# A change to a kernel

A Trainium2 kernel in raw Bass. Each change is traced through the code before it is run; then its result is given, and at the end why.

## The inputs

From the reference program:

~~~python
kernel_name = 'mk_perceiver_d1_seqx_r4_5b818a'
~~~

The reference program's inputs, by name, type and shape:

~~~text
x: float32 [2, 256, 256]
ctx_1024: float32 [2, 4096, 256]
L0_xattn_w_q: float32 [256, 1024]
L0_xattn_w_k: float32 [256, 1024]
L0_xattn_w_v: float32 [256, 1024]
L0_xattn_w_o: float32 [1024, 256]
L0_attn_wq: float32 [256, 256]
L0_attn_wk: float32 [256, 256]
L0_attn_wv: float32 [256, 256]
L0_attn_wo: float32 [256, 256]
L0_ffn_Wg: float32 [256, 8]
L0_ffn_bg: float32 [8]
L0_ffn_W1: float32 [8, 256, 256]
L0_ffn_b1: float32 [8, 256]
L0_ffn_W2: float32 [8, 256, 256]
L0_ffn_b2: float32 [8, 256]
~~~

## The kernel

This version passes the check below. Parts that the changes do not touch are left out, as marked.

~~~python
import math
from contextlib import ExitStack
import concourse.bass as bass
from concourse import mybir
FP32 = mybir.dt.float32
FP16 = mybir.dt.float16
BF16 = mybir.dt.bfloat16
ALU = mybir.AluOpType
ACT = mybir.ActivationFunctionType
AX = mybir.AxisListType
P = 128
B, TQ, TK, D = 2, 256, 4096, 256
T = B * TQ
NT = T // P
NC = D // P
# ... lines 16 to 24 stand in the diff
WS = 16.0
XSCALE = XD ** -0.5 / WS
MS = 256.0
SH, SD = 16, 16
E, F = 8, 256
EPS = 1e-5
ES = 256.0
IQ = 11
DV = 7
TC = 9
PLACED = TC + 13
LN = 9
SCORE_BANKS = ((0, 1), (3, 4))
ACC = 2
FREE = 3
PK = 4
PV = 5
MX = 6
SIDE = 7
# ... lines 44 to 50 stand in the diff
TURN_IN = {3: 0, 4: 1, 5: 2, 6: 3}
VARIANCE_IN, ROOT_IN, NORMALISED_IN, XT_IN = 3, 4, 5, 7
OUT_AT, NORM_AT, OT_AT, Y_AT = 4, 5, 6, 9
BY_ACT = (0, 2, 3)
ZERO_AT = 5
PLACE_AT = {4: None, 8: 0, 11: 1, 14: 2, 17: 3, 20: 4, 23: 5}
W1_IN = {0: 0, 2: 1, 4: 2, 6: 3}
VALUES_AT = {0: (1, (0,)), 1: (1, (1,)), 2: (2, (0, 1)), 3: (3, (0, 1)), 4: (4, (0, 1)), 6: (5, (0, 1)),
             8: (6, (0, 1)), 10: (7, (0, 1))}
INVERSES_AT = {1: (0, 1, 2, 3), 2: (4, 5, 6, 7), 3: (8, 9, 10)}
PLACED_AT = {6: 0, 7: 1, 8: 2, 9: 3}
UNIT_AT = {10 + u: u for u in range(16)}
HIGH_AT = {22: 4, 24: 5, 26: 6, 28: 7}
LOW_AT = {23: 4, 25: 5, 27: 6, 29: 7}
OUT_BANKS = ((6, 7), (4, 5))
XN_BANKS, GATE_BANKS, BEST_BANKS, SUM_BANKS = (2, 4), (3, 5), (3, 7), (0, 6)
HIDDEN_BANK = 1
MASK_BANKS = (3, 3) + (3, 7) * (E - 1)
LAST = E * NC
BEHIND = 3
AVERAGE_AFTER = {4: (0, None), 6: (1, 0), 8: (2, 1), 9: (3, 2), 10: (None, 3)}
TURN_AFTER, PROJECT_AFTER, NORMALISE_AFTER = 13, 15, 11
TURN_OUT_AT, PROJECT_AT, TURN_XN_AT, LOGITS_AT = 3, 5, 10, 12
TURNED_AT, RESIDUAL_AT, NORMAL_AT, PARTS_AT, GATES_AT = 3, 6, 9, 10, 13
ROW_BANKS = (4, 5, 7)
PLACE_BANKS = (((4, 7), (4, 7)), ((4, 5), (6, 7)))
UNIT_BANKS = ((6, 3), (0, 2))
NU = 2 * KCH
NP = 8
NX = 4
NV = 4
OW = XD + XD + 2
AW = XD + 2
PSHIFT = 6.0 * math.log(2.0) / XSCALE
def perceiver(nc, x, ctx, wq, wk, wv, wo, aq, ak, av, ao, gw, gb, w1, b1, w2, b2, out):
# ... lines 86 to 88 left out
    def sem(name):
        return stack.enter_context(nc.semaphore(name))
    with stack:
# ... lines 92 to 101 left out
        v_sb = sb("v_sb", [P, NV, CS, 2, OW], FP16)
# ... lines 103 to 131 left out
        last_raw = sb("last_raw", [P, CS, D])
# ... lines 133 to 139 left out
        nat = spare[:, :].bitcast(FP16).rearrange("p (n i w) -> p n i w", n=NAT, i=2)
# ... lines 141 to 155 left out
        raw32 = last_raw[:, :, :].rearrange("p t c -> p (t c)")
# ... lines 157 to 159 left out
        halves = k32[:, 4096:8192].rearrange("p (k s w) -> p s k w", k=2, s=2)
        ratio = [k32[:, 0:2048].rearrange("p (k w) -> p k w", k=2),
                 k32[:, 2048:4096].rearrange("p (k w) -> p k w", k=2),
                 halves[:, 0, :, :],
                 lo32[:, 4096:6144].rearrange("p (k w) -> p k w", k=2),
                 v32[:, 0:2048].rearrange("p (k w) -> p k w", k=2),
                 halves[:, 1, :, :],
                 lo32[:, 6144:8192].rearrange("p (k w) -> p k w", k=2),
                 hi32[:, 0:2048].rearrange("p (k w) -> p k w", k=2)]
        root = [halves[:, 1, :, :]] + [m.rearrange("p (k w) -> p k w", k=2)
# ... lines 170 to 177 left out
        vx = s32[:, 0:2048].rearrange("p (t h d) -> p t h d", t=NT, h=SH)
        orec = sb("orec", [P, B, 2, SH])
        sel = sb("sel", [P, 2, P])
        head_rows = sb("head_rows", [P, 4])
        gather = sb("gather", [P, 240])
        vecs = sb("vecs", [P, 3])
        rvec = sb("rvec", [P, 10])
        ones1 = sb("ones1", [1, P])
        rank = sb("rank", [P, NT, E])
        gw_sb = sb("gw_sb", [P, NC, E])
        gb_sb = sb("gb_sb", [1, E])
        b1_T = sb("b1_T", [P, E * NC])
        lg = sb("lg", [P, NT, E])
        ge = sb("ge", [P, NT, E])
        best = sb("best", [P, NT, E])
        sel_b = sb("sel_b", [E, E, P], BF16)
        gs = sb("gs", [P, 4, NT])
        best_T = p32[0:E, 0:T]
        best_b = p32[0:E, T:T + T // 2].bitcast(BF16)
        b2_sb = o_raw[0:E, :]
        b1_raw = o_norm[0:E * NC, 0:P]
        s_const = sem("s_const")
        s_x = sem("s_x")
        s_ctx = [sem(f"s_ctx{i}") for i in range(KCH)]
        s_raw = [sem(f"s_raw{i}") for i in range(KCH)]
        s_wqk = [sem("s_wqk0"), sem("s_wqk1")]
        s_wv = [sem("s_wv0"), sem("s_wv1")]
        s_wo = [sem("s_wo0"), sem("s_wo1")]
        s_ln = sem("s_ln")
        s_sd = sem("s_sd")
        s_xt = sem("s_xt")
        s_xc = sem("s_xc")
        s_th = sem("s_th")
        s_tl = sem("s_tl")
# ... lines 212 to 217 stand in the diff
        s_wvl = sem("s_wvl")
        s_q = sem("s_q")
        s_k = sem("s_k")
        s_v = sem("s_v")
        s_mx = sem("s_mx")
        s_mt = sem("s_mt")
        s_sc = sem("s_sc")
        s_pv = sem("s_pv")
        s_qh = sem("s_qh")
        s_kh = sem("s_kh")
        s_vc = sem("s_vc")
        s_mr = sem("s_mr")
        s_exp = sem("s_exp")
        s_ql = sem("s_ql")
        s_kl = sem("s_kl")
        s_red = sem("s_red")
        s_mn = sem("s_mn")
        s_mz = sem("s_mz")
        s_hi = sem("s_hi")
        s_ah = sem("s_ah")
        s_lo = sem("s_lo")
        s_vl = sem("s_vl")
        s_or = sem("s_or")
        s_rs = sem("s_rs")
        s_on = sem("s_on")
        s_tt = sem("s_tt")
        s_te = sem("s_te")
        s_yx = sem("s_yx")
        s_ya = sem("s_ya")
        s_aw = sem("s_aw")
        s_ew = sem("s_ew")
        s_eh = sem("s_eh")
        s_el = sem("s_el")
        s_xl = sem("s_xl")
# ... lines 252 to 268 left out
        s_nm = sem("s_nm")
        s_qx = sem("s_qx")
        s_lx = sem("s_lx")
        s_sl = sem("s_sl")
        s_iq = sem("s_iq")
        s_pl = sem("s_pl")
        s_pq = sem("s_pq")
        s_pk = sem("s_pk")
        s_vp = sem("s_vp")
        s_vx = sem("s_vx")
        s_dd = sem("s_dd")
        s_rt = sem("s_rt")
        s_r2 = sem("s_r2")
        s_ra = sem("s_ra")
        s_lg = sem("s_lg")
        s_wt = sem("s_wt")
        s_o = sem("s_o")
        s_oe = sem("s_oe")
        s_ot = sem("s_ot")
        s_on2 = sem("s_on2")
        s_gl = sem("s_gl")
        s_g = sem("s_g")
        s_ge = sem("s_ge")
        s_bt = sem("s_bt")
        s_bc = sem("s_bc")
        s_h = sem("s_h")
        s_hg = sem("s_hg")
        s_hm = sem("s_hm")
        s_dv = sem("s_dv")
        def at_least(eng, semaphore, count):
            if not (isinstance(count, int) and count <= 0):
                eng.wait_ge(semaphore, count)
        def raw_parts(i):
            b, u = divmod(i, KCH)
            if b == 0:
# ... lines 304 to 316 stand in the diff
            else:
# ... lines 318 to 333 stand in the diff
            return g // 4 * len(BY_ACT) + BY_ACT.index(g % 4) + 1
        def score_bank(n, pair, h):
            return SCORE_BANKS[pair % 2 if more_after(n) else 0][h]
        def more_after(n):
            return n < STEPS - 1
        def out_bank(n):
            return {STEPS - 2: FREE, STEPS - 3: SIDE}.get(n, PV)
        def row_bank(i, b):
            return ROW_BANKS[i % len(ROW_BANKS)] if b else PV
        def square_of(i, b):
            if b == 0 and i >= 4:
                return raw32[:, (i - 4) * TQ:(i - 3) * TQ]
            return square[:, i % 2 if b else i, :]
        def root_of(gg):
            return root[gg if gg < 4 else 1 + (gg - 4) % 3]
        def head_part(gg, kt, heads):
            return ratio[gg][:, kt, heads.start * TQ:heads.stop * TQ]
        def attn_units():
            return [(((b * 4 + g) * 2 + kt) * 2 + jj, b * 4 + g, b, g, kt, jj) for b in range(B)
                    for g in range(4) for kt in range(2) for jj in range(2)]
        def tail_sp(sp):
            sp.dma_start(gw_sb[:, :, :], gw.rearrange("(c p) e -> p c e", p=P)).then_inc(s_small, 16)
            sp.dma_start(gb_sb[:, :], gb.rearrange("(a e) -> a e", a=1)).then_inc(s_small, 16)
            sp.wait_ge(s_yx, STEPS)
            sp.dma_start(b1_raw[:, :], b1.rearrange("e (i p) -> (e i) p", p=P)).then_inc(s_small, 16)
            sp.dma_start(b2_sb[:, :], b2).then_inc(s_small, 16)
            for b in range(B):
                sp.wait_ge(s_x1, B + b + 1)
                sp.dma_start(out.rearrange("b (t p) c -> b p t c", p=P)[b, :, :, :],
                             x_sb[:, 2 * b:2 * b + 2, :]).then_inc(s_out, 16)
            sp.wait_ge(s_out, B * 16)
        def tail_constants(pool):
            for i, tile in enumerate((sel[:, :, :], sel_b[:, :, :], gather[:, :])):
                nc.gpsimd.memset(tile, 0.0).then_inc(s_tc, 1)
                pool.wait_ge(s_tc, i + 1)
# ... lines 369 to 396 left out
        def place_product(pool, product):
            parts = ((0, 0), (0, 1), (1, 0), (0, 2), (1, 1), (2, 0))[product]
            for w, part in enumerate(parts):
# ... lines 400 to 709 left out
        def root_of_variance(act, i, tiles):
            act.wait_ge(s_ln, LN * i + 3)
            nc.scalar.activation(rstd[:, tiles], var[:, tiles], ACT.Sqrt).then_inc(s_sd, 1)
        def expert_quarter(k):
            parts = (w1_p, w2_p)[k // 4]
            experts = slice(k % 4 * (E // 4), (k % 4 + 1) * (E // 4))
            return [w_raw[:, k % 4 * 1024:(k % 4 + 1) * 1024]] + \
                [parts[:, i, experts, :, :].rearrange("p e c n -> p (e c n)") for i in range(2)]
        def split_experts_high(act, k):
# ... lines 719 to 723 left out
            raw, high, _ = expert_quarter(k)
            nc.scalar.activation(high, raw, ACT.Copy, scale=ES).then_inc(s_eh, 1)
        def split_experts_low(dve, k):
            dve.wait_ge(s_eh, k + 1)
            raw, high, low = expert_quarter(k)
            nc.vector.scalar_tensor_tensor(low, raw, ES, high, ALU.mult, ALU.subtract) \
# ... lines 730 to 867 left out
        def row_vectors(dve):
# ... lines 869 to 884 left out
            sign, value, first, temp = (rvec[:, i:i + 1] for i in range(6, 10))
            nc.vector.tensor_tensor(first, r0, r1, ALU.add)
# ... lines 887 to 950 left out
        def tail_dve(dve, variance, normalised):
# ... lines 952 to 1010 left out
            def shifted_logits(b):
                tiles = slice(2 * b, 2 * b + 2)
                dve.wait_ge(s_gl, b + 1)
                logits = ps[:, GATE_BANKS[b], 2 * b * E:(2 * b + 2) * E].rearrange("p (t e) -> p t e", e=E)
                link(b, 1, nc.vector.tensor_reduce(gs[:, 0, tiles], logits, AX.X, ALU.max))
                nc.vector.tensor_tensor(lg[:, tiles, :], logits, per_token(gs[:, 0, tiles]), ALU.subtract) \
                    .then_inc(s_g, 1)
            def first_best(b):
                tiles = slice(2 * b, 2 * b + 2)
                tt, reduce = nc.vector.tensor_tensor, nc.vector.tensor_reduce
                dve.wait_ge(s_ge, b + 1)
                link(b, 3, reduce(gs[:, 1, tiles], ge[:, tiles, :], AX.X, ALU.add))
                link(b, 4, nc.vector.reciprocal(gs[:, 1, tiles], gs[:, 1, tiles]))
                link(b, 5, tt(lg[:, tiles, :], ge[:, tiles, :], per_token(gs[:, 1, tiles]), ALU.mult))
                link(b, 6, reduce(gs[:, 2, tiles], lg[:, tiles, :], AX.X, ALU.max))
                link(b, 7, tt(best[:, tiles, :], lg[:, tiles, :], per_token(gs[:, 2, tiles]), ALU.is_equal))
                dve.wait_ge(s_tc, TC)
                link(b, 8, tt(best[:, tiles, :], best[:, tiles, :], rank[:, tiles, :], ALU.mult))
                link(b, 9, reduce(gs[:, 3, tiles], best[:, tiles, :], AX.X, ALU.max))
                tt(best[:, tiles, :], best[:, tiles, :], per_token(gs[:, 3, tiles]), ALU.is_equal) \
# ... lines 1031 to 1047 left out
            first_best(0)
            for gg in range(4, 8):
                take_average(gg)
            normalise(1)
            for k in range(B * LAST):
                if k == RESIDUAL_AT:
                    residual(1)
                    variance(4, slice(2, NT))
                if k == NORMAL_AT:
                    normalised(4, slice(2, NT))
                if k == PARTS_AT:
                    take_normalised(1)
                if k == GATES_AT:
                    shifted_logits(1)
                if k == LAST:
                    first_best(1)
                if k == LAST + 4:
                    add_experts(0)
                masked(k)
            add_experts(1)
        block = stack.enter_context(nc.Block())
        @block.sync
        def _(sp):
            wqk_cols = [w.rearrange("(c p) n -> p c n", p=P) for w in (wq, wk)]
            wv_cols = wv.rearrange("(c p) n -> p c n", p=P)
            def load_wqk(par, hp):
                for i, w in enumerate(wqk_cols):
                    sp.dma_start(wqk_raw[:, par, i, :, :], w[:, :, bass.ds(hp * P, P)]) \
                        .then_inc(s_wqk[par], 16)
            def load_wv(par, hp):
                sp.dma_start(wv_raw[:, par, :, :], wv_cols[:, :, bass.ds(hp * P, P)]) \
                    .then_inc(s_wv[par], 16)
            def load_wo(par, hp):
                sp.dma_start(wo_raw[:, par, :], wo[bass.ds(hp * P, P), :]).then_inc(s_wo[par], 16)
            sp.dma_start(x_sb[:, :, :], x.rearrange("b (t p) c -> p (b t) c", p=P)).then_inc(s_x, 16)
# ... lines 1083 to 1089 stand in the diff
                    first = 4 * (u % 2) + 2 * i
# ... lines 1091 to 1102 stand in the diff
            for u in range(1, KCH + 1):
                if u < KCH:
                    turn_context(u, 0)
                turn_context(u - 1, 1)
                if u - 1 in (3, 5):
                    load_context((u - 4) // 2)
            for u in range(2, KCH):
                load_context(u)
                if u in (3, 5):
                    turn_context(KCH + u // 4, 0)
                    turn_context(KCH + u // 4, 1)
            def load_experts(w):
                sp.dma_start(w_raw.rearrange("p (m n) -> p m n", n=F),
                             w.rearrange("e (c p) n -> p (e c) n", p=P)).then_inc(s_ew, 16)
            def step(n):
                par, (hp, b) = n % 2, ORDER[n]
                if n + 2 < STEPS:
                    sp.wait_ge(s_q, n + 1)
                    sp.wait_ge(s_wkl, n + 1)
                    load_wqk(par, ORDER[n + 2][0])
                if more_after(n):
                    at_least(sp, s_wvl, n)
                    load_wv(1 - par, ORDER[n + 1][0])
                at_least(sp, s_yx, n - 1)
                load_wo(par, hp)
                if n == DONE0:
                    sp.wait_ge(s_v, DONE0 * KCH)
                    for i, w in enumerate((aq, ak, av, ao)):
                        sp.dma_start(a_raw[:, i, :, :], w.rearrange("(t p) n -> p t n", p=P)) \
                            .then_inc(s_aw, 16)
                    load_experts(w1)
                if not more_after(n):
                    sp.wait_ge(s_el, 4)
# ... lines 1136 to 1145 stand in the diff
            def transposes_x():
                pe.wait_ge(s_ln, LN)
                for c in range(NC):
                    for t in range(NT):
                        mm = pe.transpose(ps[:, MX + c, t * P:(t + 1) * P],
                                          xn[:, t, c * P:(c + 1) * P], ident[:, :])
                    mm.then_inc(s_xt, 1)
            def project_q(n, par, b):
                at_least(pe, s_vl, (n - 2) * KCH + Q_IN + 1)
                pe.wait_ge(s_wqk[par], load_count(n, par, 32))
                for c in range(NC):
                    mm = pe.matmul(ps[:, PV if n else MX, 0:TQ], wqk_raw[:, par, 0, c, :],
                                   xnT[:, c, b * TQ:(b + 1) * TQ],
                                   start=(c == 0), stop=(c == NC - 1))
                mm.then_inc(s_q, 1)
# ... lines 1161 to 1167 stand in the diff
                for c in range(NC):
                    for i, (w, y) in enumerate(((wk_hi, ctx_hi), (wk_hi, ctx_lo), (wk_lo, ctx_hi))):
                        mm = pe.matmul(ps[:, bank, :], w[:, par, c, :], y[:, b, j, c, :],
                                       start=(c == 0 and i == 0), stop=(c == 1 and i == 2))
                mm.then_inc(s_k, 1)
            def project_first_k(j, part):
                keys, bank = slice(512 * j, 512 * (j + 1)), (PV, PK)[j % 2]
                if part == 0:
                    at_least(pe, s_kl, j - 1)
                    if j == 0:
                        pe.wait_ge(s_wkl, 1)
                    pe.wait_ge(s_dh[j], 16)
                    for w in (wk_hi, wk_lo):
                        for c in range(NC):
                            pe.matmul(ps[:, bank, :], w[:, 0, c, :], ctx_hi[:, 0, j, c, :],
                                      start=(w is wk_hi and c == 0), stop=False)
                    return
                pe.wait_ge(s_dl[j], 16)
                for c in range(NC):
                    mm = pe.matmul(ps[:, bank, :], wk_hi[:, 0, c, :], ctx_lo[:, 0, j, c, :],
                                   start=False, stop=(c == NC - 1))
                mm.then_inc(s_k, 1)
            def subtract_high(j):
                pe.wait_ge(s_kh, j + 1)
                pe.matmul(ps[:, (PV, PK)[j % 2], :], minus[:, :], k_p[:, 0, 0, 512 * j:512 * (j + 1)],
                          start=False, stop=True, skip_group_check=True).then_inc(s_kn, 1)
            def project_v(j, n, par, b, bank, halves=(0, 1)):
                if j == 0 and 0 in halves:
                    pe.wait_ge(s_wvl, n + 1)
                for t in [2 * half + i for half in halves for i in range(2)]:
                    toks = slice(t * P, (t + 1) * P)
                    k = 0
                    for c in range(NC):
                        for y, w in ((ctx_hi, wv_hi), (ctx_hi, wv_lo), (ctx_lo, wv_hi)):
# ... lines 1202 to 1204 left out
                if 1 in halves:
# ... lines 1206 to 1299 left out
            def pv(g, s, n):
# ... lines 1301 to 1303 left out
                if s % CS == 0:
                    pe.wait_ge(s_vl, n * KCH + s // CS + 1)
                for h in range(2):
                    for t in range(2):
                        queries, at = slice(t * P, (t + 1) * P), (2 * h + t) * AW
                        value = v_sb[:, s // CS % NV, s % CS, h, :]
# ... lines 1310 to 1318 left out
            def pv_before(n, q, slots):
                for s in slots:
                    g = (n * PERIODS + q - 1) * 4 + s
                    if g >= 0:
                        pv(g, g % SLOTS, g // SLOTS)
            def step(n):
                par, b, first = n % 2, ORDER[n][1], n == 0
                for q in range(PERIODS):
                    at_least(pe, s_exp, 4 * (n * PERIODS + q))
# ... lines 1328 to 1338 left out
                    if m < STEPS:
                        pe.wait_ge(s_red, (n + 1) * NU + 2 * q + 2)
                        project_k(j, m, m % 2, ORDER[m][1], MX)
                    else:
                        pe.wait_ge(s_red, (n + 1) * NU + 2 * q + 2)
                        project_v(0, n + 1, 1 - par, ORDER[n + 1][1], MX)
# ... lines 1345 to 1347 left out
                    if q == PERIODS - 1:
# ... lines 1349 to 1358 left out
                    if q == Q_IN and n + 2 < STEPS:
                        project_q(n + 2, par, ORDER[n + 2][1])
# ... lines 1361 to 1367 left out
            def last_step(n):
                par, b = n % 2, ORDER[n][1]
# ... lines 1370 to 1374 left out
                    if s == OT_AT:
                        turn_output(n - 1)
                    if s == Y_AT:
                        project_o(n - 1, 1 - par)
                    if s in PLACED_AT:
                        place_rows(pe, 0, PLACED_AT[s])
                    if s in UNIT_AT:
                        m, gg, _, i, kt, jj = units[UNIT_AT[s]]
                        distances(pe, m, 0, i, kt, jj)
                for pair in range(PAIRS_A_STEP):
                    pe.wait_ge(s_exp, 2 * (n * PAIRS_A_STEP + pair))
                    if pair == 0:
                        scores_begin(n)
                    shifts(n, (pair,))
                    scores(n, pair, par)
                    beside(2 * pair)
                    q, half = divmod(pair, 2)
                    if pair in VALUES_AT:
                        j, parts = VALUES_AT[pair]
                        values_bank_free(n, j)
                        project_v(j, n, par, b, PV, parts)
                    pv_before(n, q, (2 * half, 2 * half + 1))
                    beside(2 * pair + 1)
            pe.wait_ge(s_const, 3)
            transposes_x()
            project_first_k(0, 0)
            pe.wait_ge(s_xc, NC)
            project_q(0, 0, 0)
            project_first_k(0, 1)
            pe.wait_ge(s_const, 5)
            for j in range(KCH):
                if j + 1 < KCH:
                    for part in range(2):
                        project_first_k(j + 1, part)
                subtract_high(j)
# ... lines 1410 to 1418 stand in the diff
            last_step(STEPS - 1)
            for s in range(SLOTS - 4, SLOTS):
                pv((STEPS - 1) * SLOTS + s, s, STEPS - 1)
            tail_pe(pe, lambda: turn_output(STEPS - 1), lambda: project_o(STEPS - 1, 1))
        @block.scalar
        def _(act):
            def split_k(n, par):
                act.wait_ge(s_wqk[par], load_count(n, par, 32))
                at_least(act, s_k, (n - 1) * KCH)
                nc.scalar.activation(wk_hi[:, par, :, :], wqk_raw[:, par, 1, :, :], ACT.Copy,
                                     scale=WS).then_inc(s_wkh, 1)
            def split_v(n, par):
                act.wait_ge(s_wv[par], load_count(n, par, 16))
                at_least(act, s_v, (n - 1) * KCH)
                nc.scalar.activation(wv_hi[:, par, :, :], wv_raw[:, par, :, :], ACT.Copy,
                                     scale=WS).then_inc(s_wvh, 1)
            def take_q(n):
                act.wait_ge(s_q, n + 1)
                nc.scalar.activation(q_hi[:, n % 3, :], ps[:, PV if n else MX, 0:TQ], ACT.Copy) \
                    .then_inc(s_qh, 1)
            def take_k(j, n, par, bank):
                act.wait_ge(s_k, n * KCH + j + 1)
                nc.scalar.activation(k_p[:, par, 0, 512 * j:512 * (j + 1)], ps[:, bank, :], ACT.Copy) \
                    .then_inc(s_kh, 1)
            def take_v(j, n, bank):
                act.wait_ge(s_v, n * KCH + j + 1)
                at_least(act, s_pv, n * SLOTS + CS * (j - NV + 1))
                nc.scalar.activation(v_sb[:, j % NV, :, :, XD:2 * XD],
                                     ps[:, bank, :].rearrange("p (t h d) -> p t h d", t=CS, h=2),
                                     ACT.Copy).then_inc(s_vc, 1)
            def take_turned_output(n):
                act.wait_ge(s_tt, n + 1)
                at_least(act, s_yx, n)
                nc.scalar.activation(o_turn[:, :], ps[:, out_bank(n), 0:TQ], ACT.Copy).then_inc(s_te, 1)
            def take_max(n):
                act.wait_ge(s_mt, n + 1)
                nc.scalar.activation(m_row[:, n % 2, :], ps[:, SIDE, 0:TQ], ACT.Copy, scale=1.0 / MS) \
                    .then_inc(s_mr, 1)
            def take_low_k(j):
                act.wait_ge(s_kn, j + 1)
                nc.scalar.activation(k_p[:, 0, 1, 512 * j:512 * (j + 1)], ps[:, (PV, PK)[j % 2], :], ACT.Copy) \
                    .then_inc(s_kl, 1)
            def exponentials(n, pair, heads):
                done = n * PAIRS_A_STEP + pair
                act.wait_ge(s_sc, done + 1)
                at_least(act, s_lo, 2 * done - NX + 2)
                for h in heads:
                    s = 2 * pair % NX
                    nc.scalar.activation(p_raw[:, s:s + 2, h, :],
                                         ps[:, score_bank(n, pair, h), :].rearrange("p (k q) -> p k q", k=2),
                                         ACT.Exp, scale=XSCALE).then_inc(s_exp, 1)
            def high(n, s):
                g = n * SLOTS + s
                act.wait_ge(s_exp, 2 * (g // 2) + 2)
                at_least(act, s_pv, g - NP + 1)
                nc.scalar.activation(p_hi[:, s % NP, :, :], p_raw[:, s % NX, :, :], ACT.Copy) \
                    .then_inc(s_ah, 1)
            def step(n):
# ... lines 1477 to 1482 stand in the diff
                    exponentials(n, 2 * q + 1, (1,))
                    if q == SPLIT_V_IN:
                        split_v(n + 1, 1 - par)
                    if q == SPLIT_K_IN and n + 2 < STEPS:
                        split_k(n + 2, par)
                    take_v(q, n, PV)
                    high(n, s + 2)
                    m, j = divmod((n + 1) * KCH + q + 1, KCH)
                    if m < STEPS:
                        take_k(j, m, m % 2, MX)
                    else:
                        take_v(0, n + 1, MX)
                    if n == DONE0 and q in TURN_IN:
                        take_turned(act, TURN_IN[q])
# ... lines 1497 to 1504 stand in the diff
                        take_q(n + 2)
                    if n == DONE0 and q == ROOT_IN:
                        root_of_variance(act, 1, slice(0, 2))
                    if n == DONE0 and q == XT_IN:
                        take_batch(act, 0)
                    if n == DONE0 + 1:
                        if q in W1_IN:
                            split_experts_high(act, W1_IN[q])
                        squares(act, q, 0)
                        rows(act, q, 0)
            def last_step(n):
                def beside(s):
                    if s == OT_AT:
                        take_turned_output(n - 1)
                    if s in HIGH_AT:
                        split_experts_high(act, HIGH_AT[s])
                    if s in PLACED_AT:
                        take_placed(act, 0, PLACED_AT[s])
                for pair in range(PAIRS_A_STEP):
                    exponentials(n, pair, (0, 1))
                    beside(2 * pair)
                    q, half = divmod(pair, 2)
                    high(n, 2 * pair)
                    if pair in VALUES_AT and 1 in VALUES_AT[pair][1]:
                        take_v(VALUES_AT[pair][0], n, PV)
                    if half == 1:
                        high(n, 2 * pair + 1)
                    beside(2 * pair + 1)
            chunks = ctx.rearrange("b (n p t) c -> b n p t c", p=P, t=8)
            for u in range(KCH):
                tiles = slice(4 * (u % 2), 4 * (u % 2) + 4)
                act.dma_start(stage[u // 4][:, u // 2 % 2, tiles, :], chunks[0, u // 2, :, tiles, :]) \
                    .then_inc(s_ctx[u], 16)
            root_of_variance(act, 0, slice(0, NT))
            split_k(0, 0)
            split_context_high(act, 0)
            split_context_high(act, 1)
# ... lines 1542 to 1544 left out
            split_context_high(act, 2)
            take_q(0)
            split_context_high(act, 3)
            for j in range(KCH):
                take_k(j, 0, 0, (PV, PK)[j % 2])
                if j >= 1:
                    take_low_k(j - 1)
                if j + LEAD < KCH:
                    split_context_high(act, j + LEAD)
# ... lines 1554 to 1557 left out
                if j in (5, 6):
                    split_context_high(act, KCH + j - 5)
            take_low_k(KCH - 1)
            take_q(1)
            take_k(0, 1, 1, PK)
# ... lines 1563 to 1568 left out
        def _(dve):
# ... lines 1570 to 1572 left out
            def variance(i, tiles):
                for t in range(NT)[tiles]:
                    last = nc.vector.bn_stats(stats[:, t, :], x_sb[:, t, :])
                ln_link(last, LN * i + 1)
                for t in range(NT)[tiles]:
                    last = nc.vector.bn_aggr(mv[:, t, :], stats[:, t, :])
                ln_link(last, LN * i + 2)
                nc.vector.tensor_scalar(var[:, tiles], mv[:, tiles, 1], EPS, None, ALU.add) \
                    .then_inc(s_ln, 1)
            def normalised(i, tiles):
                v, r, nw = var[:, tiles], rstd[:, tiles], newton[:, tiles]
# ... lines 1584 to 1590 left out
                for t in range(NT)[tiles]:
                    last = nc.vector.tensor_scalar(xn[:, t, :], x_sb[:, t, :], mv[:, t, 0:1],
                                                   rstd[:, t:t + 1], ALU.subtract, ALU.mult)
                last.then_inc(s_ln, 1)
            def layernorm(i, tiles):
                variance(i, tiles)
                normalised(i, tiles)
            def low_part(lo, raw, hi):
                return nc.vector.scalar_tensor_tensor(
                    lo.rearrange("p c n -> p (c n)"), raw.rearrange("p c n -> p (c n)"), WS,
# ... lines 1601 to 1633 left out
            def take_v(j, n, bank):
                dve.wait_ge(s_vc, n * KCH + j + 1)
                chunk = v_sb[:, j % NV, :, :, :]
                nc.vector.tensor_tensor(chunk[:, :, :, 0:XD],
                                        ps[:, bank, :].rearrange("p (t h d) -> p t h d", t=CS, h=2),
                                        chunk[:, :, :, XD:2 * XD], ALU.subtract).then_inc(s_vl, 1)
            def split_p(g, s):
                dve.wait_ge(s_exp, 2 * (g // 2) + 2)
                at_least(dve, s_pv, g - NP + 1)
                nc.vector.tensor_copy(p_hi[:, s % NP, :, :].rearrange("p h q -> p (h q)"),
                                      p_raw[:, s % NX, :, :].rearrange("p h q -> p (h q)")) \
                    .then_inc(s_hi, 1)
            def take_output(n, g):
                dve.wait_ge(s_pv, g + 1)
                at_least(dve, s_on, n)
                nc.vector.tensor_copy(o_acc[:, :, :, :].rearrange("p h t n -> p (h t n)"),
                                      ps[:, ACC, 0:4 * AW]).then_inc(s_or, 1)
            def normalise(n):
                dve.wait_ge(s_or, n + 1)
                nc.vector.reciprocal(o_rcp[:, :, :], o_acc[:, :, :, XD]).then_inc(s_rs, 1)
                dve.wait_ge(s_rs, n + 1)
                at_least(dve, s_tt, n)
                nc.vector.tensor_tensor(
                    o_norm[:, :].rearrange("p (t h d) -> p h t d", h=2, t=2),
                    o_acc[:, :, :, 0:XD], o_rcp[:, :, :].unsqueeze(3).to_broadcast([P, 2, 2, XD]),
                    ALU.mult) \
                    .then_inc(s_on, 1)
            def add_output(n, b):
                dve.wait_ge(s_yx, n + 1)
                at_least(dve, s_ya, n)
                rows = x_sb[:, 2 * b:2 * b + 2, :].rearrange("p t c -> p (t c)")
                nc.vector.tensor_tensor(rows, rows, ps[:, out_bank(n), :], ALU.add) \
                    .then_inc(s_ya, 1)
            def step(n):
# ... lines 1668 to 1673 stand in the diff
                    if q == PERIODS - 1:
                        take_max(n + 1)
                    if q == OT_IN and not first:
                        normalise(n - 1)
                    split_p(n * SLOTS + 4 * q + 1, 4 * q + 1)
                    if q == SPLIT_V_IN:
                        split_v(n + 1, 1 - par)
                    if q == SPLIT_K_IN and n + 2 < STEPS:
                        split_k(n + 2, par)
                    take_v(q, n, PV)
                    m, j = divmod((n + 1) * KCH + q + 1, KCH)
                    if m < STEPS:
# ... lines 1686 to 1693 stand in the diff
                        add_output(n - 1, ORDER[n - 1][1])
                    if q == Q_IN and n + 2 < STEPS:
                        take_q(n + 2)
                    if first and q == Q_IN:
                        dve.wait_ge(s_const, 4)
                        row_vectors(dve)
                    if n == DONE0 and q == VARIANCE_IN:
                        dve.wait_ge(s_ya, DONE0)
                        variance(1, slice(0, 2))
                    if n == DONE0 and q == NORMALISED_IN:
                        normalised(1, slice(0, 2))
                    if n == DONE0 + 1 and q in W1_IN:
                        split_experts_low(dve, W1_IN[q])
            def last_step(n):
                units = attn_units()
                def beside(s):
                    if s == OUT_AT:
                        take_output(n - 1, n * SLOTS - 1)
                    if s == NORM_AT:
                        normalise(n - 1)
                    if s == Y_AT:
                        add_output(n - 1, ORDER[n - 1][1])
                    if s == 0:
                        low_rows(dve, 7, 0)
                    for k in INVERSES_AT.get(s, ()):
                        inverses(dve, 0, k)
                    if s in LOW_AT:
                        split_experts_low(dve, LOW_AT[s])
                    if s in PLACED_AT:
                        take_placed_keys(dve, 0, PLACED_AT[s])
                    if s in UNIT_AT:
                        m, gg, _, i, kt, jj = units[UNIT_AT[s]]
                        ratios(dve, m, gg, 0, kt, jj)
                for pair in range(PAIRS_A_STEP):
                    beside(2 * pair)
                    q, half = divmod(pair, 2)
                    if half == 0:
# ... lines 1731 to 1753 left out
            take_k(0, 1, 1, PK)
# ... lines 1755 to 1763 left out
        def _(pool):
# ... lines 1765 to 1774 left out
            for i in range(KCH + EARLY):
                split_context_low(pool, nc.gpsimd, i)
# ... lines 1777 to 1819 left out
~~~

## The check

Each version is built for the chip and then run in the instruction-level simulator with its race detector on. The run must end, and the outputs must be finite and agree with the reference within bounds. A version can fail by a data race, a semaphore race, a deadlock, NaN or inf, wrong values, a read of memory that it has not written, or a refusal by the build. The simulator fills memory that was never written with NaN and refuses most reads of bytes that still belong to an earlier tile. The race detector takes semaphore waits and drains, with what follows from them, as order. Queue order serves between TensorE's matmuls and transposes, except in the row-tile case below; on another engine it does not order a compute instruction's write after an earlier compute instruction's read, whatever the distance. It also counts as data races, when nothing orders them, two engines on one PSUM bank and 32-partition quadrant, reads included; two matmuls from different row tiles of one tiling mode into one bank and quadrant; and two Pool instructions in which different Q7 cores both read or both write the same 16 partitions, the cores being counted from each operand's start partition. A wait on an engine's compute instruction covers its earlier compute instructions. Most reads of SBUF or PSUM bytes last written under another tensor's name are refused, padding included.

## Change 1, to the kernel above

~~~diff
--- before.py
+++ after.py
@@ -16,9 +16,10 @@
 XH, XD = 16, 64
 HP = XH // 2
 STEPS = HP * B
-ORDER = tuple((i // 2, i % 2) for i in range(STEPS - 6)) + tuple(
+ORDER = ((0, 0), (1, 0), (0, 1), (1, 1)) + tuple((i // 2, i % 2) for i in range(4, STEPS - 6)) + tuple(
     (hp, b) for b in range(B) for hp in range(HP - 3, HP))
 DONE0 = STEPS - 3
+FIRST1 = 2
 SLOTS = TK // P
 KCH = TK // 512
 CS = 512 // P
@@ -44,7 +45,7 @@
 PERIODS = SLOTS // 4
 PAIRS_A_STEP = SLOTS // 2
 EARLY = 2
-SPLIT_AT = {q: q + EARLY for q in range(KCH - EARLY)}
+SPLIT_AT = {g: (KCH + EARLY + g // 2, g % 2) for g in range(2 * (KCH - EARLY))}
 NAT = 8
 LEAD = 4
 OT_IN, Y_IN, SPLIT_V_IN, SPLIT_K_IN, Q_IN = 1, 2, 3, 4, 6
@@ -212,6 +213,8 @@
         s_dh = [sem(f"s_dh{i}") for i in range(NAT)]
         s_dl = [sem(f"s_dl{i}") for i in range(NAT)]
         s_kn = sem("s_kn")
+        s_t2 = sem("s_t2")
+        s_t3 = sem("s_t3")
         s_wkh = sem("s_wkh")
         s_wkl = sem("s_wkl")
         s_wvh = sem("s_wvh")
@@ -304,13 +307,13 @@
                 n = u // 2
                 parts = [(stage[n // 2][:, n % 2, 4 * (u % 2):4 * (u % 2) + 4, :], slice(0, CS))]
             elif u == KCH - 1:
-                parts = [(last_raw[:, :, :], slice(0, CS))]
+                parts = [(last_raw[:, 2 * h:2 * h + 2, :], slice(2 * h, 2 * h + 2)) for h in range(2)]
             else:
                 parts = [(raw1[m][:, u + 1, :, :], slice(2 * m, 2 * m + 2)) for m in range(2)]
             return [(raw.rearrange("p t (c k) -> p t c k", c=NC), tiles) for raw, tiles in parts]
         def nat_part(i, low, tiles):
             return nat[:, i % NAT, low, :].rearrange("p (c t k) -> p t c k", c=NC, t=CS)[:, tiles, :, :]
-        def split_context_high(act, i):
+        def split_context_high(act, i, halves=(0, 1)):
             b, u = divmod(i, KCH)
             if b == 0:
                 act.wait_ge(s_ctx[u], 16)
@@ -318,16 +321,25 @@
                 act.wait_ge(s_raw[u], 32)
             if i >= NAT:
                 act.wait_ge(s_dh[i % NAT], 16)
-            for raw, tiles in raw_parts(i):
+            parts = raw_parts(i)
+            for raw, tiles in [parts[h] for h in halves if h < len(parts)]:
                 last = nc.scalar.activation(nat_part(i, 0, tiles), raw, ACT.Copy)
-            last.then_inc(s_th, 1)
-        def split_context_low(eng, ops, i):
-            eng.wait_ge(s_th, i + 1)
+            if 1 in halves:
+                last.then_inc(s_th, 1)
+            else:
+                last.then_inc(s_t2, 1)
+        def split_context_low(eng, ops, i, halves=(0, 1)):
+            if 1 in halves:
+                eng.wait_ge(s_th, i + 1)
+            else:
+                eng.wait_ge(s_t2, i - KCH - EARLY + 1)
             if i >= NAT:
                 eng.wait_ge(s_dl[i % NAT], 16)
-            for raw, tiles in raw_parts(i):
+            parts = raw_parts(i)
+            for raw, tiles in [parts[h] for h in halves if h < len(parts)]:
                 last = ops.tensor_tensor(nat_part(i, 1, tiles), raw, nat_part(i, 0, tiles), ALU.subtract)
-            last.then_inc(s_tl, 1)
+            if 1 in halves:
+                last.then_inc(s_tl if i < KCH + EARLY else s_t3, 1)
         def load_count(n, par, each):
             return (n - par) * (each // 2) + each
         def high_by_act(g):
@@ -1083,7 +1095,7 @@
             chunks = ctx.rearrange("b (n p t) c -> b n p t c", p=P, t=8)
             load_wqk(0, 0)
             load_wv(0, 0)
-            load_wqk(1, 0)
+            load_wqk(1, ORDER[1][0])
             def load_context(u):
                 for i in range(2):
                     to = last_raw[:, 2 * i:2 * i + 2, :] if u == KCH - 1 else raw1[i][:, u + 1, :, :]
@@ -1091,12 +1103,17 @@
                     sp.dma_start(to, chunks[1, u // 2, :, first:first + 2, :]).then_inc(s_raw[u], 16)
             def turn_context(i, low):
                 b, u = divmod(i, KCH)
+                def low_done(i):
+                    if i < KCH + EARLY:
+                        sp.wait_ge(s_tl, i + 1)
+                    else:
+                        sp.wait_ge(s_t3, i - KCH - EARLY + 1)
                 if low:
-                    sp.wait_ge(s_tl, i + 1)
+                    low_done(i)
                 else:
                     sp.wait_ge(s_th, i + 1)
                     if b == 1 and u >= 1:
-                        sp.wait_ge(s_tl, i)
+                        low_done(i - 1)
                 sp.dma_start((ctx_hi, ctx_lo)[low][:, b, u, :, :].rearrange("p c (t k) -> p (c t) k", t=CS),
                              nat[:, i % NAT, low, :], transpose=True).then_inc((s_dh, s_dl)[low][i % NAT], 16)
             turn_context(0, 0)
@@ -1136,10 +1153,14 @@
                     load_experts(w2)
             for n in range(STEPS):
                 if n == 2:
-                    for u in range(EARLY, KCH):
+                    for u in range(EARLY, KCH - 3):
                         turn_context(KCH + u, 0)
                         turn_context(KCH + u, 1)
                 step(n)
+                if n == 2:
+                    for u in range(KCH - 3, KCH):
+                        turn_context(KCH + u, 0)
+                        turn_context(KCH + u, 1)
             tail_sp(sp)
         @block.tensor
         def _(pe):
@@ -1161,7 +1182,7 @@
             def project_k(j, n, par, b, bank):
                 if j == 0:
                     pe.wait_ge(s_wkl, n + 1)
-                if n == 1:
+                if n == FIRST1:
                     pe.wait_ge(s_dh[j], 32)
                     pe.wait_ge(s_dl[j], 32)
                 keys = slice(512 * j, 512 * (j + 1))
@@ -1410,9 +1431,9 @@
                 maxima(2 * j, 0, 0)
                 maxima(2 * j + 1, 0, 0)
             pe.wait_ge(s_kl, KCH - 1)
-            project_q(1, 1, 1)
+            project_q(1, 1, ORDER[1][1])
             pe.wait_ge(s_kl, KCH)
-            project_k(0, 1, 1, 1, PK)
+            project_k(0, 1, 1, ORDER[1][1], PK)
             max_rows(0)
             for n in range(STEPS - 1):
                 step(n)
@@ -1477,6 +1498,9 @@
                 par, first = n % 2, n == 0
                 for q in range(PERIODS):
                     s = 4 * q
+                    if n * PERIODS + q in SPLIT_AT:
+                        i, half = SPLIT_AT[n * PERIODS + q]
+                        split_context_high(act, i, (half,))
                     exponentials(n, 2 * q, (0, 1))
                     exponentials(n, 2 * q + 1, (0,))
                     high(n, s)
@@ -1497,8 +1521,6 @@
                     if q == PERIODS - 1:
                         take_max(n + 1)
                     high(n, s + 3)
-                    if first and q in SPLIT_AT:
-                        split_context_high(act, KCH + SPLIT_AT[q])
                     if q == OT_IN and not first:
                         take_turned_output(n - 1)
                     if q == Q_IN and n + 2 < STEPS:
@@ -1668,6 +1690,9 @@
                 par, first = n % 2, n == 0
                 for q in range(PERIODS):
                     maxima(2 * q, n + 1)
+                    if n * PERIODS + q in SPLIT_AT:
+                        i, half = SPLIT_AT[n * PERIODS + q]
+                        split_context_low(dve, nc.vector, i, (half,))
                     if n == DONE0 + 1 and q >= 1:
                         low_rows(dve, q - 1, 0)
                     maxima(2 * q + 1, n + 1)
@@ -1686,8 +1711,6 @@
                         take_k(j, m, m % 2, MX)
                     else:
                         take_v(0, n + 1, MX)
-                    if first and q in SPLIT_AT:
-                        split_context_low(dve, nc.vector, KCH + SPLIT_AT[q])
                     if q == 0 and not first:
                         take_output(n - 1, n * SLOTS - 1)
                     if q == Y_IN and not first:
~~~

### Trace

1. Hunks in order.
 - `ORDER` now begins (0,0),(1,0),(0,1),(1,1), and `FIRST1 = 2` is added.
 - `SPLIT_AT` maps g = 0..11 to (chunk 10..15, half).
 - Semaphores `s_t2` and `s_t3` are new.
 - `raw_parts` cuts `last_raw` in two.
 - Both context splits take `halves`.
 - `load_wqk(1, ORDER[1][0])` replaces head pair 0.
 - `turn_context` waits through `low_done`.
 - SP turns chunks 10..12 before `step(2)` and 13..15 after it.
 - `project_k` waits on `s_dh`/`s_dl` at n == 2.
 - The opening `project_q` and `project_k` use batch `ORDER[1][1]` = 0.
 - ACT splits at the start of a period; DVE splits between its two `maxima`.

2. Does `ORDER` still cover all work? Indices 4..9 give (2,0),(2,1),(3,0),(3,1),(4,0),(4,1). The tail gives (5,0),(6,0),(7,0),(5,1),(6,1),(7,1). That makes 16 distinct pairs. Batch 0 sits at 0,1,4,6,8,10,11,12, so `dve.wait_ge(s_ya, DONE0)` with 13 still covers batch 0's last addition. The weight loads take `ORDER[n + 2][0]`, `ORDER[n + 1][0]` and `hp`. Slot 1 of `wqk_raw` gets hp 1, and wv for step 1 comes from `step(0)`. These agree.

3. Do the half counts agree? Chunk 10 on ACT at g=0 runs parts[0] and increments `s_t2` to 1. At g=1 it runs parts[1] and takes `s_th` from 10 to 11. DVE half 0 waits `s_t2` >= 10-8-2+1 = 1, and half 1 waits `s_th` >= 11. A middle chunk, 13 (g=6,7), uses `s_t2` 4 and `s_th` 14. The last, 15 (g=10,11, step 1 q=2,3), uses `s_t2` 6 and `s_th` 16. DVE takes `s_t3` to 6. Chunks of batch 0 have one part, and `h < len(parts)` leaves h=0, so `last` exists. Their default halves include 1, so `s_th` and `s_tl` count as before. `last_raw` parts have shape [P,2,2,128], matching `nat_part` with two tiles.

4. Could different engines' increments meet one wait? Pool makes `s_tl` 1..10 (`range(KCH + EARLY)`), and DVE alone makes `s_t3`. `low_done(9)` gives `s_tl` >= 10; `low_done(10)` gives `s_t3` >= 1. Each has a single producer. The second half of chunk 10 waits again for `s_dh[2]` >= 16. The second DMA on that semaphore needs `s_th` >= 11, which comes after that wait. On DVE the second `s_dl[2]` DMA needs `s_t3` >= 1, also later.

5. Can a half be overwritten early in `nat`? ACT writes slot 2 for chunk 10 after `s_dh[2]` >= 16. The Pool read of the old high part in chunk 2 must be over too. `act.wait_ge(s_raw[u], 32)` covers it: `load_context(2)` is issued after `turn_context(7, 1)`, which waited `s_tl` >= 8. The same holds for chunks 11..15. DVE writes the low slot after `s_dl` >= 16. While DVE reads half 0, ACT writes half 1, and the tile ranges 0:2 and 2:4 are disjoint. The turn waits on the second half's increment, and a wait on a compute instruction covers that engine's earlier compute instructions.

6. Raw data now lives until step 1 q=3. Could a turn overwrite it? The definitions of `raw1` and `stage` are left out. The u+1 index and the wait on the previous chunk suggest that chunk u's turn lands on raw chunk u-1. The high turn of i waits `low_done(i - 1)`: for 10 it is Pool's tenth, for 15 it is `s_t3` >= 5, DVE's chunk 14. That DVE instruction itself followed ACT's read through `s_th`. The low turn comes after it on SP, so the same waits precede it. `last_raw` is reused only by `square_of` in step 14, as far as the printed lines show.

7. The removed wait at n=1: does anything depend on it? `project_k(0, 1, 1, 0, PK)` reads `ctx_hi[:, 0, 0]` and its low part, whose DMAs PE already awaited in `project_first_k` (`s_dh[0]`, `s_dl[0]` >= 16). If `stage` lay under `k_p` of parity 1, ACT's `take_k(0, 1, 1, PK)` would need all stage reads finished. PE waited `s_dl[7]` >= 16, whose DMA followed `s_tl` >= 8 and so `s_th` >= 8; `s_k` carries that to ACT. The order survives. Bank PK is guarded by `pe.wait_ge(s_kl, KCH)`.

8. Does PE get batch 1 before its first read? With `divmod((n+1)*8+q+1, 8)`, `project_k(0, 2)` is in step 0 q=7, and j=1..7 are in step 1 q=0..6. Each waits `s_dh[j]` and `s_dl[j]` >= 32, which means chunk 8+j. Step 2's values read the same chunks later on the PE queue.

9. Can those waits form a cycle? SP `step(0)` and `step(1)` need `s_q` 2, `s_wkl` 2 and `s_wvl` 1, all early. Chunks 10..12 need `s_th` 13 and `s_t3` 3, reached at step 0 q=5, while PE wants them at step 1 q=1,2,3. SP `step(2)` needs `s_q` 3 (step 0 q=6), `s_wkl` 3 (q=4), `s_wvl` 2 (q=3) and `s_yx` 1. The last is the output projection of step 0. Its PE call is in unseen lines, but DVE's `add_output(n - 1, ...)` is at `Y_IN` = 2 of step 1. PE wants chunk 13 only at q=4, after that. Had 13 been wanted at or before q=2 there would be a loop; there is not. Chunk 14 is split at q=0,1 and wanted at q=5; 15 is split at q=2,3 and wanted at q=6. The load of wo for step 0 precedes all this.

10. Does DVE's earlier position block it? In period q DVE waits for ACT's start of q before `maxima(2q+1)`. PE's `s_red` wait of (n+1)*16+2q+2 needs that maximum. ACT's start of q needs its period q-1, among others `take_k` from PE's q-1, `take_q` at q=6, and `high` with g = 4q-1, which needs `s_pv` >= 4q-8, work of earlier periods; its split also waits `s_raw` and `s_dh`, whose DMAs SP issues before `step(0)`. At step 1 q=0, ACT must have finished `take_max(1)`, whose DVE part is in step 0 q=7. At step 1 q=1 `take_turned_output(0)` stands at ACT's end of the period, so `normalise(0)`, later in DVE's q=1, is not held by it. Nothing closes a circle.

11. Legality of operands: ACT Copy and DVE subtract on SBUF slices as before; the transposes stay on the SP queue alone, so no second stream arises, the hazard the Trainium skill names in DMA: Bandwidth & Descriptors. No SBUF tensor is added. Two semaphores join the list.

12. Weighing: no fault follows from the printed lines. The riskiest new access is the high turn of 13..15 onto batch 1 context space while DVE still works on the raw halves; `low_done(i - 1)` closes it. The remaining risk is an unseen waiter on `s_tl` above 10 or an unseen line tied to step 1 being batch 1. The forecast is a pass.

Verdict before the run: it passes the check (chance of passing: 86 in 100).

### Result

The version passed the check. It also gave the right result on a Trainium2 chip.

## Why change 1 passed

A near version failed with a semaphore race:

~~~text
SemaphoreRace: DVE (I-21477) increments semaphore 129:s_tl from 10 to 11 and is not ordered after SP (I-110)'s wait for it >= 10, which can be met by Pool (I-23788) (incremented it to 10) and also by this update: on hardware the wait may pass after either.
~~~

From that version to this one (the hunks that bear on the fault; 6 others are left out):

~~~diff
--- before.py
+++ after.py
@@ -17,7 +17,8 @@
 HP = XH // 2
 STEPS = HP * B
-ORDER = tuple((i // 2, i % 2) for i in range(STEPS - 6)) + tuple(
+ORDER = ((0, 0), (1, 0), (0, 1), (1, 1)) + tuple((i // 2, i % 2) for i in range(4, STEPS - 6)) + tuple(
     (hp, b) for b in range(B) for hp in range(HP - 3, HP))
 DONE0 = STEPS - 3
+FIRST1 = 2
 SLOTS = TK // P
 KCH = TK // 512
@@ -213,4 +214,6 @@
         s_dl = [sem(f"s_dl{i}") for i in range(NAT)]
         s_kn = sem("s_kn")
+        s_t2 = sem("s_t2")
+        s_t3 = sem("s_t3")
         s_wkh = sem("s_wkh")
         s_wkl = sem("s_wkl")
@@ -319,17 +322,23 @@
             if i >= NAT:
                 act.wait_ge(s_dh[i % NAT], 16)
-            for raw, tiles in raw_parts(i):
+            parts = raw_parts(i)
+            for raw, tiles in [parts[h] for h in halves if h < len(parts)]:
                 last = nc.scalar.activation(nat_part(i, 0, tiles), raw, ACT.Copy)
-            last.then_inc(s_th, 1)
+            if 1 in halves:
+                last.then_inc(s_th, 1)
+            else:
+                last.then_inc(s_t2, 1)
         def split_context_low(eng, ops, i, halves=(0, 1)):
-            if 0 in halves:
+            if 1 in halves:
                 eng.wait_ge(s_th, i + 1)
-                if i >= NAT:
-                    eng.wait_ge(s_dl[i % NAT], 16)
+            else:
+                eng.wait_ge(s_t2, i - KCH - EARLY + 1)
+            if i >= NAT:
+                eng.wait_ge(s_dl[i % NAT], 16)
             parts = raw_parts(i)
             for raw, tiles in [parts[h] for h in halves if h < len(parts)]:
                 last = ops.tensor_tensor(nat_part(i, 1, tiles), raw, nat_part(i, 0, tiles), ALU.subtract)
             if 1 in halves:
-                last.then_inc(s_tl, 1)
+                last.then_inc(s_tl if i < KCH + EARLY else s_t3, 1)
         def load_count(n, par, each):
             return (n - par) * (each // 2) + each
@@ -1095,10 +1104,15 @@
             def turn_context(i, low):
                 b, u = divmod(i, KCH)
+                def low_done(i):
+                    if i < KCH + EARLY:
+                        sp.wait_ge(s_tl, i + 1)
+                    else:
+                        sp.wait_ge(s_t3, i - KCH - EARLY + 1)
                 if low:
-                    sp.wait_ge(s_tl, i + 1)
+                    low_done(i)
                 else:
                     sp.wait_ge(s_th, i + 1)
                     if b == 1 and u >= 1:
-                        sp.wait_ge(s_tl, i)
+                        low_done(i - 1)
                 sp.dma_start((ctx_hi, ctx_lo)[low][:, b, u, :, :].rearrange("p c (t k) -> p (c t) k", t=CS),
                              nat[:, i % NAT, low, :], transpose=True).then_inc((s_dh, s_dl)[low][i % NAT], 16)
@@ -1165,5 +1183,5 @@
                 if j == 0:
                     pe.wait_ge(s_wkl, n + 1)
-                if n == 1:
+                if n == FIRST1:
                     pe.wait_ge(s_dh[j], 32)
                     pe.wait_ge(s_dl[j], 32)
@@ -1672,4 +1691,7 @@
                 for q in range(PERIODS):
                     maxima(2 * q, n + 1)
+                    if n * PERIODS + q in SPLIT_AT:
+                        i, half = SPLIT_AT[n * PERIODS + q]
+                        split_context_low(dve, nc.vector, i, (half,))
                     if n == DONE0 + 1 and q >= 1:
                         low_rows(dve, q - 1, 0)
@@ -1684,9 +1706,5 @@
                     if q == SPLIT_K_IN and n + 2 < STEPS:
                         split_k(n + 2, par)
-                    if first and q in SPLIT_AT:
-                        split_context_low(dve, nc.vector, KCH + SPLIT_AT[q], (0,))
                     take_v(q, n, PV)
-                    if first and q in SPLIT_AT:
-                        split_context_low(dve, nc.vector, KCH + SPLIT_AT[q], (1,))
                     m, j = divmod((n + 1) * KCH + q + 1, KCH)
                     if m < STEPS:
~~~

The easiest thing to break was the completion count of the low split. Pool makes the first `KCH + EARLY` = 10 low parts and DVE the rest, while SP reads the count.

In the near version `last.then_inc(s_tl, 1)` served both engines, and DVE ran chunk 10's second half before `take_k`. The message names DVE's update from 10 to 11 as unordered after SP's wait for >= 10, which Pool also meets. The wait is likely the one in `turn_context(9, 1)`.

The starting kernel shared `s_tl` too, but its DVE split stood after `take_k` in the period. At step 0, q = 0 that K chunk came from `project_k` with n == 1, j = 1, which waited `s_dl[1]` >= 32. That is the DMA SP issued after its wait for `s_tl` >= 10, so DVE's update likely came after the wait. The near version lost this order by moving the split. This version lacks it too, since `FIRST1 = 2` takes those PE waits out of step 0.

What holds now is `last.then_inc(s_tl if i < KCH + EARLY else s_t3, 1)` with `low_done`: Pool alone raises `s_tl` to 10, and DVE alone raises `s_t3` to 6. The deciding rule, that a wait must not be open both to one engine's increment and, in its place, to another engine's unordered one, is stated by the message.

The trace in hindsight. Step 4 decided it: Pool alone makes `s_tl` 1..10, DVE alone `s_t3`, so each SP wait has one producer. That is the near version's fault, closed by the right line.

Recounted and found to hold: the order positions 0, 1, 4, 6, 8, 10, 11, 12; `s_t2` and `s_t3` up to 6; K chunk 13 wanted at step 1 q = 4.

Step 6's "reused only by `square_of`" speaks for the printed lines alone, and its guess about `raw1` goes beyond them. Step 7's overlap of `stage` and `k_p` is conditional, and step 9 places the output projection in unseen lines. The pass shows no fault from these in the simulator, and the chip run gave right results. The trace did not notice that dropping the n == 1 waits removed the order which had made a shared `s_tl` safe.

To carry over. When a split moves earlier, or a wait between two engines is dropped, check each semaphore that more than one engine increments: the moved increment may have been ordered after another engine's wait only through that path, and a separate semaphore per producer removes the dependence where each producer's increments are on one engine's compute instructions, as here.
